# A change to a kernel

A Trainium2 kernel in raw Bass. Each change is traced through the code before it is run; then its result is given, and at the end why.

## The inputs

From the reference program:

~~~python
kernel_name = 'mk_early_fusion_embed_d1_tok_img2048_r4_a52673'
~~~

The reference program's inputs, by name, type and shape:

~~~text
x: float32 [16, 64, 64, 2]
x_txt: int32 [16, 128]
L0_tok_A: float32 [64, 64, 64, 2]
L0_tok_B: float32 [64, 64, 2]
L0_tok_log_dt: float32 [64, 1]
L0_txt_catid_time_matrix: float32 [168, 512]
L0_attn_W_in: float32 [2192, 512]
L0_attn_conv_w: float32 [1152, 4]
L0_attn_conv_b: float32 [1152]
L0_attn_dt_bias: float32 [16]
L0_attn_A_log: float32 [16]
L0_attn_D: float32 [16]
L0_attn_norm_w: float32 [1024]
L0_attn_W_out: float32 [512, 1024]
L0_ffn_gate_weight: float32 [32, 512]
L0_ffn_gate_up_proj: float32 [32, 384, 512]
L0_ffn_down_proj: float32 [32, 512, 192]
L0_ffn_similarity: float32 [32, 32]
~~~

## The kernel

This version passes the check below. Parts that the changes do not touch are left out, as marked.

~~~python
import concourse.bass as bass
from concourse import mybir
from contextlib import ExitStack
FP32 = mybir.dt.float32
BF16 = mybir.dt.bfloat16
I32 = mybir.dt.int32
U32 = mybir.dt.uint32
ALU = mybir.AluOpType
ACT = mybir.ActivationFunctionType
AX = mybir.AxisListType
P = 128
class Scope:
    def __init__(self, nc, ctx, tag):
        self.nc, self.ctx, self.tag = nc, ctx, tag
    def sb(self, name, shape, dt=FP32):
        return self.ctx.enter_context(self.nc.sbuf_tensor(f"{self.tag}_{name}", shape, dt))
    def bank(self, name, shape):
        return self.ctx.enter_context(self.nc.psum_tensor(f"{self.tag}_{name}", shape, FP32))
    def sem(self, name):
        return self.ctx.enter_context(self.nc.semaphore(f"{self.tag}_{name}"))
class Chain:
    def __init__(self, engine, sem):
        self.engine, self.sem, self.n = engine, sem, 0
    def mark(self, ins):
        ins.then_inc(self.sem, 1)
        self.n += 1
        return self.n
    def wait(self, n=None):
        self.engine.wait_ge(self.sem, self.n if n is None else n)
    def step(self, ins):
        self.mark(ins)
        self.wait()
    def restart(self):
        self.wait()
        self.engine.sem_clear(self.sem)
        self.n = 0
def wait_before(engine, sem, count):
    if not isinstance(count, int) or count > 0:
        engine.wait_ge(sem, count)
TOK_H, TOK_N, TOK_C, TOK_L = 64, 64, 16, 512
GH = 4
GROUPS = 2
TOK_ITERS = TOK_H // (GH * GROUPS)
VCOLS = 64
UROWS = TOK_L // VCOLS
NEUMANN = 4
R_DA, R_DAT, R_DB, R_POW, R_OUT = 4, 5, 6, 7, 16
ROUNDS = 17
def build_tokens(nc, d_u, d_v, d_b, d_c, d_ldt, d_h1):
    with ExitStack() as ctx:
# ... lines 51 to 85 left out
        ACT_N = len(act_rounds)
        dve_rounds = [r for r in range(ROUNDS) if r not in (R_DA, R_DAT, R_OUT)]
        DVE_N = len(dve_rounds)
        def act_before(r):
            return sum(q < r for q in act_rounds)
        def dve_before(r):
            return sum(q < r for q in dve_rounds)
        with nc.Block() as block:
            @block.sync
            def _(sp):
                sp.dma_start(b_all[:], d_b).then_inc(params_in, 16)
                sp.dma_start(c_all[:], d_c).then_inc(params_in, 16)
                sp.dma_start(hdt[:], d_ldt).then_inc(params_in, 16)
                with sp.Fori(0, TOK_ITERS) as i:
                    sp.wait_ge(raw_used, i * GROUPS)
                    sp.dma_start(u_raw[:], d_u[:, bass.ds(i * (GROUPS * GH), GROUPS * GH), :]).then_inc(raw_in, 16)
                    sp.dma_start(v_raw[:], d_v[:, bass.ds(i * (GROUPS * GH), GROUPS * GH), :]).then_inc(raw_in, 16)
                for g in range(GROUPS):
                    sp.wait_ge(out_done[g], 16 * TOK_ITERS)
            @block.gpsimd
            def _(pool):
# ... lines 107 to 121 left out
                with pool.Fori(0, TOK_ITERS) as i:
                    pool.wait_ge(raw_in, i * 32 + 32)
                    for g in range(GROUPS):
# ... lines 125 to 131 left out
                        own.mark(nc.gpsimd.tensor_tensor(v_raw[:, g * GH:(g + 1) * GH, :], v_raw[:, g * GH:(g + 1) * GH, :], hd, ALU.mult))
                        own.wait(own.n - 1)
                        own.mark(nc.gpsimd.tensor_tensor(x[:, g], u_raw[:, g * GH:(g + 1) * GH, :], su, ALU.mult))
                        own.wait(own.n - 1)
                        own.mark(nc.gpsimd.tensor_tensor(xt[:, g], v_raw[:, g * GH:(g + 1) * GH, :], sv, ALU.mult))
                        own.wait(own.n)
                        pool.sem_inc(raw_used, 1)
                        nc.gpsimd.tensor_tensor(f[:, g], x[:, g], idb, ALU.add).then_inc(x_ready[g], 1)
# ... lines 140 to 214 left out
            def _(act):
                act.wait_ge(params_in, 48)
                act.wait_ge(consts, 8)
                nc.scalar.activation(hdt[:], hdt[:], ACT.Exp).then_inc(hdt_done, 1)
                act.wait_ge(hdt_done, 1)
                nc.scalar.mul(hdt[:], hdt[:], 0.5).then_inc(hdt_done, 1)
# ... lines 221 to 237 left out
D = 512
KD = D // P
SLOTS = 168
SEQ_TOK, SEQ_TXT = 64, 128
SEQ = SEQ_TOK + SEQ_TXT
BATCH = 16
D_IN = 1024
MI = D_IN // P
NH, HP, NS = 16, 64, 64
TAPS = 4
PAD = TAPS - 1
COL_Z, COL_X, COL_B = 0, D_IN, 2 * D_IN
COL_DT, COL_C = COL_B + NS, COL_B + NS + NH
PROJ = COL_C + NS
TB, TC = MI, MI + 1
EPS = 1e-5
E, TOPK, PRIM = 32, 8, 4
SEC = TOPK - PRIM
TOKENS = BATCH * SEQ
ROWS = TOKENS + P
XW = D + E
EXP_TILES = TOKENS // P
SLOT_COLS = E * EXP_TILES + 1
PAIRS = BATCH // 2
def row_chunks(n, size):
    return [(a, min(size, n - a)) for a in range(0, n, size)]
def build_table(nc, win, d_win, d_cat, d_ptab, d_ztab):
    parts = row_chunks(SLOTS, P)
    chunks = row_chunks(PROJ, D)
    with ExitStack() as ctx:
# ... lines 268 to 300 left out
        with nc.Block() as block:
            @block.sync
            def _(sp):
                for n, (a, k) in enumerate(parts):
                    sp.dma_start(cat[0:k, n], d_cat[a:a + k, :]).then_inc(cat_in, 16)
                sp.dma_start(win[:], d_win.rearrange("(k p) n -> p k n", p=P)).then_inc(win_in, 16)
                for n, (a, k) in enumerate(parts):
                    sp.wait_ge(probs_done, n + 1)
                    sp.dma_start(d_ptab[a:a + k, :], ex[0:k, n]).then_inc(stored, 16)
                for n, (a, k) in enumerate(parts):
                    sp.wait_ge(z_read, (n + 1) * len(chunks))
                    sp.dma_start(d_ztab[a:a + k, :], zt[0:k, n]).then_inc(stored, 16)
                sp.wait_ge(stored, 64)
            @block.gpsimd
            def _(pool):
                nc.gpsimd.memset(ident[:], 0.0).then_inc(consts, 1)
                nc.gpsimd.memset(mhalf[:], -0.5).then_inc(consts, 1)
                pool.wait_ge(consts, 2)
                nc.gpsimd.affine_select(out=ident[:], in_=ident[:], compare_op=ALU.not_equal, fill=1.0,
                                        base=0, pattern=[[-1, P]], channel_multiplier=1).then_inc(consts, 1)
                for n, (a, k) in enumerate(parts):
                    pool.wait_ge(ve_done, n + 1)
                    nc.gpsimd.tensor_tensor(rstd[0:k, n:n + 1], ve[0:k, n:n + 1], mhalf[0:k, n:n + 1],
                                            ALU.pow).then_inc(rstd_done, 1)
            @block.scalar
            def _(act):
                for n, (a, k) in enumerate(parts):
                    act.wait_ge(nmx_done, n + 1)
                    nc.scalar.activation(ex[0:k, n], cat[0:k, n], ACT.Exp, bias=nmx[0:k, n:n + 1],
                                         accum_out=sm[0:k, n:n + 1]).then_inc(ex_done, 1)
                for n, (a, k) in enumerate(parts):
                    act.wait_ge(t_done, n + 1)
                    nc.scalar.copy(xnt[:, :, a:a + k], (ps_t, ps_t2)[n][:, :, 0:k]).then_inc(xnt_done, 1)
            @block.vector
            def _(dve):
                own = Chain(dve, dve_own)
                for n, (a, k) in enumerate(parts):
                    dve.wait_ge(cat_in, 32)
                    nc.vector.tensor_reduce(nmx[0:k, n:n + 1], cat[0:k, n], AX.X, ALU.max, negate=True).then_inc(nmx_done, 1)
                for n, (a, k) in enumerate(parts):
                    dve.wait_ge(ex_done, n + 1)
# ... lines 342 to 376 left out
RING = 3
PROJ_TILES = ([(COL_B, NS + NH, TB), (COL_C, NS, TC)] + [(COL_X + m * P, P, m) for m in range(MI)]
              + [(COL_Z + m * P, P, m) for m in range(MI)])
CONV_TILES = [TB, TC] + list(range(MI))
N_PROJ, N_CONV = len(PROJ_TILES), len(CONV_TILES)
N_XT = 2 * 2 * 2
N_Y = 2 * MI // 2
N_WO = 3
USES_DVE = N_XT + N_Y + N_WO
USES = N_PROJ + USES_DVE
Q_ROWS, Q_EXP, Q_ONE_HOTS, Q_SIM = (3, 4, 5), 7, 13, 15
EARLY = 6
S0 = P
S1 = SEQ - S0
def build_layer(nc, win, macc, a):
    with ExitStack() as ctx:
# ... lines 393 to 425 left out
        dtn = s.sb("dtn", [NH, 2, SEQ])
# ... lines 427 to 429 left out
        m0 = s.sb("m0", [P, 2, NH, SEQ])
# ... lines 431 to 454 left out
        oh = s.sb("oh", [P, 3, TOPK, E])
# ... lines 456 to 462 left out
        pos = s.sb("pos", [P, 3, E])
        posk = s.sb("posk", [P, 3, TOPK])
# ... lines 465 to 497 left out
        nax_done = s.sem("nax_done")
        sp_done = s.sem("sp_done")
# ... lines 500 to 537 left out
        scat = s.sem("scat")
        dve_own = s.sem("dve_own")
        act_own = s.sem("act_own")
        N_PAR = 13
        with nc.Block() as block:
            @block.sync
            def _(sp):
# ... lines 545 to 556 left out
                def load_tokens(i):
                    src = bass.AP(a["h1"].tensor, i * (2 * TOK_H * VCOLS),
                                  [[VCOLS, P], [TOK_C * TOK_H * VCOLS, UROWS], [1, VCOLS]])
                    sp.dma_start(hin[:].rearrange("p (i j) -> p i j", j=VCOLS), src).then_inc(tok_in, 16)
                def store_rows(k):
                    sp.wait_ge(x2_done, k * 3 + 3)
                    for b in range(2):
                        sp.dma_start(a["out"][bass.ds(k * (2 * SEQ) + b * SEQ, SEQ_TOK), :],
                                     hres[b * SEQ_TOK:(b + 1) * SEQ_TOK, 0]).then_inc(h_out, 16)
                        sp.dma_start(a["out"][bass.ds(k * (2 * SEQ) + b * SEQ + SEQ_TOK, SEQ_TXT), :],
                                     hres[:, 1 + b]).then_inc(h_out, 16)
                def store_routed(k):
                    sp.wait_ge(mk_done, k + 1)
                    for b in range(2):
                        sp.dma_start(a["xg"][bass.ds(k * (2 * SEQ) + b * SEQ, SEQ_TOK), :],
                                     x2[b * SEQ_TOK:(b + 1) * SEQ_TOK, 0]).then_inc(x2_out, 16)
                        sp.dma_start(a["xg"][bass.ds(k * (2 * SEQ) + b * SEQ + SEQ_TOK, SEQ_TXT), :],
                                     x2[:, 1 + b]).then_inc(x2_out, 16)
                def pair(i, first=False, last=False):
                    if not first:
                        store_rows(i - 1)
                    sp.wait_ge(td_in_done, i + 1)
                    sp.dma_start(a["cum"].rearrange("b h t -> h b t"), td_in[0:NH]).then_inc(cum_out, 16)
                    sp.wait_ge(cum_out, i * 16 + 16)
                    for b in range(2):
                        sp.dma_start(m0[:, b], a["cum"][b:b + 1].rearrange("b h t -> b (h t)").to_broadcast([P, NH * SEQ]).rearrange("p (h t) -> p h t", h=NH)).then_inc(cum_in, 16)
                        sp.dma_start(m1[:, b], a["cum"][b:b + 1, :, S0:SEQ].to_broadcast([S1, NH, S1])).then_inc(cum_in, 16)
                    if not first:
                        store_routed(i - 1)
                    if not last:
                        sp.wait_ge(xn_done, i + 1)
                        sp.wait_ge(hin_copied, i + 1)
                        load_tokens(i + 1)
# ... lines 590 to 595 left out
                store_routed(PAIRS - 1)
                sp.wait_ge(h_out, PAIRS * 64)
                sp.wait_ge(x2_out, PAIRS * 64)
            @block.gpsimd
            def _(pool):
# ... lines 601 to 633 left out
                def gather_rows(dst, table, index, b, sem):
                    off = bass.IndirectOffsetOnAxis(ap=index[:, b:b + 1], axis=0)
                    pool.indirect_dma_start(out=dst, out_offset=None, in_=a[table], in_offset=off,
                                            bounds_check=SLOTS - 1).then_inc(sem, 16)
                def next_tokens(i):
                    own.step(nc.gpsimd.tensor_copy(txt_n[:], txt[:, bass.ds(i * 2, 2)]))
                    wait_before(pool, ring_pe, i * USES - USES_DVE)
                    own.step(nc.gpsimd.tensor_tensor(txt_z[:], txt_n[:], zero_i[:], ALU.add))
                    for b in range(2):
                        gather_rows(zt[:, b], "ztab", txt_z, b, gat_z)
                    pool.wait_ge(ve_done, i + 1)
                    nc.gpsimd.tensor_tensor(rstd1[:], ve1[:], mhalf[:, 0:1], ALU.pow).then_inc(rstd_done, 1)
                def fill_lists(k):
                    pool.wait_ge(slot_done, k + 1)
                    own.step(nc.gpsimd.tensor_tensor(slotf[:], posk[:], on[:], ALU.add))
                    own.step(nc.gpsimd.tensor_copy(slot[:], slotf[:]))
                    for j in range(3):
                        for c in range(TOPK):
                            pool.indirect_dma_start(
                                out=a["slots"], out_offset=bass.IndirectOffsetOnAxis(ap=slot[:, j, c:c + 1], axis=0),
                                in_=toki[:, j:j + 1], in_offset=None,
                                bounds_check=P * SLOT_COLS - 1, oob_is_err=False).then_inc(scat, 16)
                def pair(i, first=False, last=False):
                    own.mark(nc.gpsimd.tensor_copy(txt_p[:], txt[:, bass.ds(i * 2, 2)]))
                    wait_before(pool, h_out, i * 64)
                    pool.wait_ge(tok_in, i * 16 + 16)
                    nc.gpsimd.tensor_tensor(hres[:, 0], hin[:], ones[:, 0:1].to_broadcast([P, D]), ALU.mult).then_inc(hin_copied, 1)
                    own.wait()
                    for b in range(2):
                        gather_rows(hres[:, 1 + b], "ptab", txt_p, b, gat_p)
                    if not first:
                        fill_lists(i - 1)
                    if not last:
                        next_tokens(i + 1)
                    pool.wait_ge(ssv_done, i + 1)
                    nc.gpsimd.tensor_tensor(rr[:], ssv[:], mhalf[:], ALU.pow).then_inc(rr_done, 1)
                    pool.wait_ge(ve2_done, i + 1)
                    nc.gpsimd.tensor_tensor(rstd[:], ve[:], mhalf[:], ALU.pow).then_inc(rstd2_done, 1)
                    own.restart()
                next_tokens(0)
                pair(0, first=True)
                with pool.Fori(1, PAIRS - 1) as i:
                    pair(i)
                pair(PAIRS - 1, last=True)
                fill_lists(PAIRS - 1)
                pool.wait_ge(scat, PAIRS * 3 * TOPK * 16)
            @block.scalar
            def _(act):
                act.wait_ge(par_in, N_PAR * 16)
                nc.scalar.activation(ea[:], ea[:], ACT.Exp).then_inc(w_done, 1)
                own = Chain(act, act_own)
                def routed_rows(k, j):
                    act.wait_ge(x2tr_done, k * 3 + j + 1)
                    nc.scalar.copy(x2t[:, j % 2], ps_tr[:]).then_inc(x2t_done, 1)
                def router_exp(k):
                    act.wait_ge(lgs_done, k + 1)
                    nc.scalar.activation(lg[:], lg[:], ACT.Exp).then_inc(lge_done, 1)
                def one_hots(k):
                    act.wait_ge(oht_pe, k + 1)
                    nc.scalar.copy(oht, ps_q[:]).then_inc(oht_done, 1)
                def projected(i, q):
                    act.wait_ge(ring_pe, i * USES + q + 1)
                    return ring[q % RING][:, 0:2 * SEQ].rearrange("p (b t) -> p b t", b=2)
                def z_silu(i, n):
                    nc.scalar.activation(zs[:, n], projected(i, 2 + MI + n), ACT.Silu).then_inc(ring_act, 1)
                def x_silu(i, n):
                    m = CONV_TILES[n]
                    k = P if m < MI else NS
                    act.wait_ge(conv_done, i * N_CONV + n + 1)
                    nc.scalar.activation(xa[0:k, m], xa[0:k, m], ACT.Silu).then_inc(silu_done, 1)
                def pair(i, first=False):
                    act.wait_ge(tr_done, i + 1)
                    nc.scalar.copy(xnt[:], ps_tr[:]).then_inc(xnt_done, 1)
                    for q in range(2 + MI):
                        _, w, m = PROJ_TILES[q]
                        k = min(w, P) if m < MI else NS
                        bank = projected(i, q)
                        if m == TB:
                            nc.scalar.copy(dtr[:], bank[NS:NS + NH]).then_inc(dtr_done, 1)
                        nc.scalar.copy(xr[0:k, m, :, PAD:PAD + SEQ], bank[0:k])
                        nc.scalar.activation(xa[0:k, m], bank[0:k], ACT.Identity, bias=cb[0:k, m:m + 1],
                                             scale=cw[0:k, m, TAPS - 1:TAPS]).then_inc(ring_act, 1)
                        if q == 3:
                            act.wait_ge(nax_done, i + 1)
                            own.step(nc.scalar.activation(dtn[:], dtn[:], ACT.Exp))
                            nc.scalar.activation(dtn[:], dtn[:], ACT.Ln, bias=1.0).then_inc(sp_done, 1)
                        if not first and q in Q_ROWS:
                            routed_rows(i - 1, Q_ROWS.index(q))
                        if not first and q == Q_EXP:
                            router_exp(i - 1)
                    for n in range(EARLY):
                        z_silu(i, n)
                        if not first and 2 + MI + n == Q_ONE_HOTS:
                            one_hots(i - 1)
                        x_silu(i, n)
                    for n in range(EARLY, MI):
                        z_silu(i, n)
                    act.wait_ge(cum_in, i * 64 + 64)
                    act.wait_ge(td_done, i + 1)
                    for b in range(2):
                        for h in range(NH):
                            nc.scalar.activation(m0[:, b, h], m0[:, b, h], ACT.Exp, bias=td[:, b, 0, h:h + 1], scale=-1.0)
                            last = nc.scalar.activation(m1[:, b, h], m1[:, b, h], ACT.Exp, bias=td[0:S1, b, 1, h:h + 1], scale=-1.0)
                        last.then_inc(e_done, 1)
                    for n in range(EARLY, N_CONV):
                        x_silu(i, n)
                    act.wait_ge(y_done, i * 2 + 2)
                    nc.scalar.activation(xa[:, 0:MI].rearrange("p m b t -> p m (b t)"), yb[:], ACT.Square).then_inc(sq_done, 1)
                    act.wait_ge(ss_done, i + 1)
                    nc.scalar.copy(ss_row[:], ps_c[0:1, 0:3 * P]).then_inc(row_done, 1)
                    own.restart()
# ... lines 745 to 752 left out
            def _(pe):
# ... lines 754 to 756 left out
                def ring_wait(i, u):
                    v = u - RING
                    if v < 0:
                        if not isinstance(i, int) or i > 0:
                            use = max(w for w in range(USES) if w % RING == u % RING)
                            pe.wait_ge(ring_dve, i * USES_DVE + (use + 1 - USES))
                    elif v < N_PROJ:
                        pe.wait_ge(ring_act, i * N_PROJ + v + 1)
                    else:
                        pe.wait_ge(ring_dve, i * USES_DVE + v - N_PROJ + 1)
                def routed_rows(k, j):
                    pe.wait_ge(x2_done, k * 3 + j + 1)
                    for t in range(KD):
                        last = tr(ps_tr[:, t], x2[:, j, t * P:(t + 1) * P], ident[:])
                    last.then_inc(x2tr_done, 1)
                def router_logits(k, j):
                    if j == 0:
                        pe.wait_ge(ssv_done, k + 1)
                    pe.wait_ge(x2t_done, k * 3 + j + 1)
                    for t in range(KD):
                        last = mm(ps_g[:, 0, j * E:(j + 1) * E], x2t[:, j % 2, t], gate[:, t], start=t == 0, stop=t == KD - 1)
                    last.then_inc(lg_pe, 1)
                def one_hots(k):
                    pe.wait_ge(oh_done, k + 1)
                    for j in range(3):
                        last = tr(ps_q[:, j], oh[:, j, PRIM:TOPK].rearrange("p k e -> p (k e)"), ident[:])
                    last.then_inc(oht_pe, 1)
                def similarities(k):
                    pe.wait_ge(oht_done, k + 1)
                    for j in range(3):
                        last = mm(ps_q[:, j], oht[:, j], sim4[:], start=True, stop=True)
                    last.then_inc(sim_pe, 1)
                def places(k):
                    pe.wait_ge(mk_done, k + 1)
                    for j in range(3):
                        mm(ps_pos[:, j], lower[:], mk[:, j], start=True, stop=False)
                        for q in range(j):
                            mm(ps_pos[:, j], ones_b[:], mk[:, q], start=False, stop=False)
                        last = mm(ps_pos[:, j], ones_b[:], macc[:], start=False, stop=True)
                    last.then_inc(pos_pe, 1)
                def pair(i, first=False):
                    pe.wait_ge(xn_done, i + 1)
                    for t in range(KD):
                        last = tr(ps_tr[:, t], xn[:, t * P:(t + 1) * P], ident[:])
                    last.then_inc(tr_done, 1)
                    pe.wait_ge(xnt_done, i + 1)
                    for q, (col, w, m) in enumerate(PROJ_TILES):
                        ring_wait(i, q)
                        if q == 9:
                            pe.wait_ge(td_in_done, i + 1)
                        bank = ring[q % RING][0:w, 0:2 * SEQ].rearrange("p (b t) -> p b t", b=2)
                        for t in range(KD):
                            mm(bank[:, :, 0:SEQ_TOK], win[:, t, col:col + w],
                               xnt[:, t].rearrange("p (b t) -> p b t", b=2), start=t == 0, stop=t == KD - 1)
                        if q == 0:
                            pe.wait_ge(gat_z, i * 32 + 32)
                        for b in range(2):
                            last = tr(bank[:, b, SEQ_TOK:SEQ], zt[:, b, col:col + w], ident[:])
                        last.then_inc(ring_pe, 1)
                        if q == 9:
                            for b in range(2):
                                tr(ps_tr[:, 0, b * 48:(b + 1) * 48], td_in[:, b, 0:S0], ident[0:48, 0:48])
                                last = tr(ps_tr[0:S1, 1, b * 48:(b + 1) * 48], td_in[:, b, S0:SEQ], ident[0:48, 0:48])
                            last.then_inc(td_tr, 1)
                        if not first and q - 1 in Q_ROWS:
                            router_logits(i - 1, Q_ROWS.index(q - 1))
                        if not first and q in Q_ROWS:
                            routed_rows(i - 1, Q_ROWS.index(q))
                        if not first and q == Q_ONE_HOTS:
                            one_hots(i - 1)
                        if not first and q == Q_SIM:
                            similarities(i - 1)
                    pe.wait_ge(silu_done, i * N_CONV + 2)
# ... lines 830 to 834 left out
                    def x_transposes(half, u):
                        for b in range(2):
                            for part, (t0, n) in enumerate(((0, S0), (S0, S1))):
                                if part == 0:
                                    ring_wait(i, u)
                                    ring_wait(i, u + 1)
                                for m in range(4):
                                    last = tr(ring[u % RING][0:n, m * P:(m + 1) * P], xa[:, half * 4 + m, b, t0:t0 + n], ident[:])
                                last.then_inc(ring_pe, 1)
                                u += 1
                        return u
# ... lines 846 to 889 left out
                for j in range(3):
                    routed_rows(PAIRS - 1, j)
                    router_logits(PAIRS - 1, j)
                one_hots(PAIRS - 1)
                similarities(PAIRS - 1)
                places(PAIRS - 1)
            @block.vector
            def _(dve):
                v = nc.vector
                own = Chain(dve, dve_own)
                dve.wait_ge(par_in, N_PAR * 16)
                dve.wait_ge(consts, 1)
                v.tensor_tensor(wout[:], wout[:], nw[:].unsqueeze(2).to_broadcast([P, MI, D]), ALU.mult).then_inc(w_done, 1)
                dve.wait_ge(w_done, 2)
                pk = prod.rearrange("p (j k e) -> p (j k) e", k=TOPK, e=E)
                ohk = oh[:].rearrange("p j k e -> p (j k) e")
                def new_tokens(i):
                    dve.wait_ge(tok_in, i * 16 + 16)
                    own.step(v.bn_stats(st[:], hin[:]))
                    own.step(v.bn_aggr(mv1[:], st[:]))
                    v.tensor_scalar(ve1[:], mv1[:, 1:2], EPS, None, ALU.add).then_inc(ve_done, 1)
                def norm_tokens(i):
                    dve.wait_ge(rstd_done, i + 1)
                    wait_before(dve, tr_done, i)
                    v.tensor_scalar(xn[:], hin[:], mv1[:, 0:1], rstd1[:], ALU.subtract, ALU.mult).then_inc(xn_done, 1)
                def routed_rows(k):
                    dve.wait_ge(rstd2_done, k + 1)
                    wait_before(dve, x2_out, k * 64)
                    for j in range(3):
                        v.tensor_scalar(x2[:, j, 0:D], hres[:, j], mv[:, j, 0:1], rstd[:, j:j + 1], ALU.subtract, ALU.mult).then_inc(x2_done, 1)
                def router_choices(k):
                    dve.wait_ge(lg_pe, k * 3 + 3)
                    lgp = ps_g[:, 0, 0:3 * E].rearrange("p (j e) -> p j e", e=E)
                    own.step(v.tensor_reduce(mx[:], lgp, AX.X, ALU.max))
                    v.tensor_tensor(lg[:], lgp, mx[:].unsqueeze(2).to_broadcast([P, 3, E]), ALU.subtract).then_inc(lgs_done, 1)
                    dve.wait_ge(lge_done, k + 1)
                    own.step(v.tensor_reduce(sm[:], lg[:], AX.X, ALU.add))
                    own.step(v.reciprocal(sm[:], sm[:]))
                    own.step(v.tensor_tensor(lg[:], lg[:], sm[:].unsqueeze(2).to_broadcast([P, 3, E]), ALU.mult))
                    for j in range(3):
                        own.step(v.max(top[:, j], lg[:, j]))
                        own.mark(v.max_index(topi[:, j], top[:, j], lg[:, j]))
                    own.step(v.tensor_reduce(sm[:], top[:], AX.X, ALU.add))
                    own.step(v.tensor_copy(topf[:], topi[:]))
                    own.step(v.tensor_scalar(sm[:], sm[:], 1e-12, None, ALU.max))
                    own.step(v.reciprocal(sm[:], sm[:]))
                    own.step(v.tensor_tensor(wts[:], top[:], sm[:].unsqueeze(2).to_broadcast([P, 3, TOPK]), ALU.mult))
                    iot = iota_e[:].unsqueeze(1).to_broadcast([P, 3 * TOPK, E])
                    v.tensor_tensor(oh[:].rearrange("p j k e -> p (j k) e"), iot,
                                    topf[:].rearrange("p j k -> p (j k)").unsqueeze(2).to_broadcast([P, 3 * TOPK, E]),
                                    ALU.is_equal).then_inc(oh_done, 1)
                    dve.wait_ge(oh_done, k + 1)
                def router_weights(k):
                    dve.wait_ge(sim_pe, k + 1)
                    own.step(v.tensor_copy(simr.rearrange("p j k e -> p j (k e)"), ps_q[:]))
                    pr = prod[:, 0:SEC * PRIM * E].rearrange("p (a b e) -> p a b e", a=SEC, b=PRIM)
                    for j in range(3):
                        own.step(v.tensor_tensor(pr, simr[:, j].unsqueeze(2).to_broadcast([P, SEC, PRIM, E]),
                                                 oh[:, j, 0:PRIM].unsqueeze(1).to_broadcast([P, SEC, PRIM, E]), ALU.mult))
                        own.step(v.tensor_reduce(sims[:, j], pr, AX.X, ALU.add))
                    own.step(v.tensor_reduce(best[:], sims[:], AX.X, ALU.max))
                    own.step(v.tensor_tensor(take[:], sims[:], best[:].unsqueeze(3).to_broadcast([P, 3, SEC, PRIM]), ALU.is_equal))
                    own.step(v.tensor_scalar(rem[:], best[:], 0.5, None, ALU.is_ge))
                    own.step(v.tensor_scalar(on[:, :, PRIM:TOPK], rem[:], -1.0, 1.0, ALU.mult, ALU.add))
                    for q in range(PRIM):
                        own.step(v.tensor_tensor(take[:, :, :, q], take[:, :, :, q], rem[:], ALU.mult))
                        own.step(v.tensor_tensor(rem[:], rem[:], take[:, :, :, q], ALU.subtract))
                    own.step(v.tensor_tensor(take[:], take[:], wts[:, :, PRIM:TOPK].unsqueeze(3).to_broadcast([P, 3, SEC, PRIM]), ALU.mult))
                    own.step(v.tensor_reduce(moved[:], take[:].rearrange("p j s q -> p j q s"), AX.X, ALU.add))
                    own.step(v.tensor_tensor(wts[:, :, 0:PRIM], wts[:, :, 0:PRIM], moved[:], ALU.add))
                    own.step(v.tensor_tensor(wts[:, :, PRIM:TOPK], wts[:, :, PRIM:TOPK], on[:, :, PRIM:TOPK], ALU.mult))
                    own.step(v.tensor_scalar(on[:], wts[:], 0.0, None, ALU.is_gt))
                    def per_choice(vals):
                        return vals.rearrange("p j k -> p (j k)").unsqueeze(2).to_broadcast([P, 3 * TOPK, E])
                    own.step(v.tensor_tensor(pk, ohk, per_choice(wts[:]), ALU.mult))
                    own.step(v.tensor_reduce(x2[:, :, D:XW], prod.rearrange("p (j k e) -> p j e k", k=TOPK, e=E), AX.X, ALU.add))
                    v.tensor_scalar(mk[:], x2[:, :, D:XW], 0.0, None, ALU.is_gt).then_inc(mk_done, 1)
                def router_places(k):
                    dve.wait_ge(pos_pe, k + 1)
                    dve.wait_ge(mk_done, k + 1)
                    own.step(v.tensor_copy(pos[:], ps_pos[:]))
                    for j in range(3):
                        own.step(v.tensor_tensor(macc[:], macc[:], mk[:, j], ALU.add))
                    for j in range(3):
                        own.step(v.tensor_tensor(pk[:, j * TOPK:(j + 1) * TOPK], oh[:, j], pos[:, j].unsqueeze(1).to_broadcast([P, TOPK, E]), ALU.mult))
                    own.step(v.tensor_reduce(posk[:].rearrange("p j k -> p (j k)"), pk, AX.X, ALU.add))
                    wait_before(dve, scat, k * (3 * TOPK * 16))
                    own.step(v.tensor_copy(posi[:], posk[:]))
                    own.step(v.tensor_scalar(posi[:], posi[:], 7, None, ALU.arith_shift_right))
                    own.step(v.tensor_copy(hif[:], posi[:]))
                    own.step(v.tensor_scalar(posk[:], posk[:], float(SLOT_COLS), None, ALU.mult))
                    own.step(v.scalar_tensor_tensor(posk[:], hif[:], -float(P * SLOT_COLS - 1), posk[:], ALU.mult, ALU.add))
                    own.step(v.scalar_tensor_tensor(posk[:], topf[:], float(EXP_TILES), posk[:], ALU.mult, ALU.add))
                    own.mark(v.tensor_copy(toki[:], tokf[:]))
                    v.tensor_scalar(on[:], on[:], -1.0e6, 1.0e6, ALU.mult, ALU.add).then_inc(slot_done, 1)
                    own.step(v.tensor_scalar(tokf[:], tokf[:], float(2 * SEQ), None, ALU.add))
                def pair(i, first=False, last=False):
                    if not first:
                        routed_rows(i - 1)
                    dve.wait_ge(dtr_done, i + 1)
                    own.step(v.tensor_scalar(dtr[:], dtr[:], dtb[:], None, ALU.add))
                    own.step(v.tensor_scalar(dtn[:], dtr[:], -1.0, None, ALU.mult))
                    v.tensor_tensor(dtn[:], dtn[:], dtr[:], ALU.min).then_inc(nax_done, 1)
                    dve.wait_ge(nax_done, i + 1)
                    def conv(n0):
                        for k in reversed(range(TAPS - 1)):
                            for n in (n0, n0 + 1):
                                m = CONV_TILES[n]
                                r = P if m < MI else NS
                                src = xr[0:r, m, :, k:k + SEQ]
                                if k < TAPS - 2:
                                    own.wait(own.n if (k, n) == (0, n0 + 1) else own.n - 1)
                                ins = v.scalar_tensor_tensor(xa[0:r, m], src, cw[0:r, m, k:k + 1], xa[0:r, m], ALU.mult, ALU.add)
                                if k == 0:
                                    ins.then_inc(conv_done, 1)
                                else:
                                    own.mark(ins)
                    dve.wait_ge(ring_act, i * N_PROJ + 2)
                    conv(0)
                    dve.wait_ge(sp_done, i + 1)
                    own.step(v.scalar_tensor_tensor(td_in[32:48], dtr[:], 0.0, dtn[:], ALU.max, ALU.add))
                    own.step(v.tensor_scalar(dtr[:], td_in[32:48], ea[:], None, ALU.mult))
                    for b in range(2):
                        step = v.tensor_tensor_scan(td_in[0:NH, b], ones[0:NH], dtr[:, b], 0.0, ALU.mult, ALU.add)
                    step.then_inc(td_in_done, 1)
                    if not first:
                        router_choices(i - 1)
                    for n in range(2, EARLY, 2):
                        dve.wait_ge(ring_act, i * N_PROJ + n + 2)
# ... lines 1019 to 1026 left out
                    v.tensor_tensor(gm[0:S1, :, SEQ:SEQ + S1], ps_g[0:S1, :, SEQ:SEQ + S1],
                                    mask[0:S1, 0:S1].unsqueeze(1).to_broadcast([S1, 2, S1]), ALU.mult).then_inc(gm_done, 1)
                    def x_dt(half, u):
                        for b in range(2):
                            for part, n in enumerate((S0, S1)):
                                dve.wait_ge(ring_pe, i * USES + u + 1)
                                dts = td[0:n, b, part, 32 + half * 8:40 + half * 8].unsqueeze(2).to_broadcast([n, 8, HP])
                                v.tensor_tensor(xdt[0:n, b, part, half * 512:(half + 1) * 512].rearrange("p (h c) -> p h c", c=HP),
                                                ring[u % RING][0:n].rearrange("p (h c) -> p h c", c=HP), dts, ALU.mult).then_inc(ring_dve, 1)
                                u += 1
                        return u
# ... lines 1038 to 1043 left out
                    for b in range(2):
                        dve.wait_ge(e_done, i * 2 + b + 1)
                        v.scalar_tensor_tensor(m0[:, b], m0[:, b], 1.0, gm[:, b, 0:SEQ].unsqueeze(1).to_broadcast([P, NH, SEQ]),
                                               ALU.min, ALU.mult)
                        v.scalar_tensor_tensor(m1[:, b], m1[:, b], 1.0, gm[0:S1, b, SEQ:SEQ + S1].unsqueeze(1).to_broadcast([S1, NH, S1]),
                                               ALU.min, ALU.mult).then_inc(m_done, 1)
                        if b == 0:
                            u = x_dt(1, u)
                    if not first:
                        router_places(i - 1)
                    if not last:
                        new_tokens(i + 1)
                    for b in range(2):
                        for m2 in range(MI // 2):
                            dve.wait_ge(ring_pe, i * USES + u + 1)
                            for m in (2 * m2, 2 * m2 + 1):
# ... lines 1060 to 1063 left out
                            u += 1
                        dve.wait_ge(ring_dve, i * USES_DVE + u - N_PROJ)
                        v.tensor_tensor(yb[:, :, b * SEQ_TOK:(b + 1) * SEQ_TOK], xr[:, 0:MI, b, PAD:PAD + SEQ_TOK],
                                        zs[:, :, b, 0:SEQ_TOK], ALU.mult)
                        v.tensor_tensor(yb[:, :, (1 + b) * P:(2 + b) * P], xr[:, 0:MI, b, PAD + SEQ_TOK:PAD + SEQ],
                                        zs[:, :, b, SEQ_TOK:SEQ], ALU.mult).then_inc(y_done, 1)
                    dve.wait_ge(cols_done, i + 1)
                    v.tensor_scalar(ssv[:], ps_c[:, 3 * P:3 * P + 3], 1.0 / D_IN, EPS, ALU.mult, ALU.add).then_inc(ssv_done, 1)
                    if not last:
                        norm_tokens(i + 1)
                    dve.wait_ge(rr_done, i + 1)
                    dve.wait_ge(gat_p, i * 32 + 32)
                    dve.wait_ge(hin_copied, i + 1)
                    for j in range(3):
                        dve.wait_ge(ring_pe, i * USES + u + 1)
                        v.scalar_tensor_tensor(hres[:, j], ring[u % RING][:], rr[:, j:j + 1], hres[:, j], ALU.mult, ALU.add).then_inc(ring_dve, 1)
                        dve.wait_ge(ring_dve, i * USES_DVE + u - N_PROJ + 1)
                        own.mark(v.bn_stats(st[:], hres[:, j]))
                        own.wait()
                        own.step(v.bn_aggr(mv[:, j], st[:]))
                        u += 1
# ... lines 1085 to 1087 left out
                norm_tokens(0)
                pair(0, first=True)
                with dve.Fori(1, PAIRS - 1) as i:
                    pair(i)
                pair(PAIRS - 1, last=True)
                routed_rows(PAIRS - 1)
                router_choices(PAIRS - 1)
                router_weights(PAIRS - 1)
                router_places(PAIRS - 1)
                own.restart()
FF = 192
FH = FF // 2
ENTRIES = 256
F_COL, F_W, F_RING, F_CW = range(4)
W_RING = 4
W_DMAS = 2
assert TOKENS * TOPK // P + E + 4 <= ENTRIES
def build_tile_table(nc, macc, tab, thr, iters, d_tab):
    with ExitStack() as ctx:
# ... lines 1107 to 1132 left out
            def _(pool):
                nc.gpsimd.memset(ones_b[:], 1.0).then_inc(made, 1)
                nc.gpsimd.memset(one[:], 1.0).then_inc(made, 1)
                nc.gpsimd.iota(gf[:], pattern=[[P, 2]], base=-1, channel_multiplier=1,
                               allow_small_or_imprecise_dtypes=True).then_inc(made, 1)
            @block.tensor
            def _(pe):
                pe.wait_ge(made, 3)
                nc.tensor.matmul(ps[:], ones_b[:], macc[:], start=True, stop=True).then_inc(counted, 1)
# ... lines 1142 to 1176 left out
            def _(sp):
                sp.wait_ge(ready, 1)
                with nc.allow_non_contiguous_dma("1024 words of the tile table"):
                    for q in range(4):
                        sp.dma_start(d_tab[q:q + 1, :].rearrange("o (a p) -> p (o a)", p=P), fi[:, q]).then_inc(table_out, 16)
                sp.wait_ge(table_out, 64)
                sp.dma_start(tab[:], d_tab.rearrange("(o q) t -> o q t", o=1)).then_inc(table_in, 16)
                sp.wait_ge(table_in, 16)
# ... lines 1185 to 1220 left out
        def entry(eng, field, t, hi):
            return eng.value_load(tab[0:1, field, bass.ds(t, 1)], min_val=0, max_val=hi)
# ... lines 1223 to 1250 left out
                def gather(t, n):
                    col = entry(pool, F_COL, t, SLOT_COLS - 1)
                    own.step(nc.gpsimd.tensor_copy(idx_g[n][:], slots[:, bass.ds(col, 1)]))
                    pool.indirect_dma_start(out=xg[n][:], out_offset=None, in_=a["xg"],
                                            in_offset=bass.IndirectOffsetOnAxis(ap=idx_g[n][:, 0:1], axis=0),
                                            bounds_check=ROWS - 1).then_inc(gathered[n], 16)
                def scatter(t, n, y_count):
                    col = entry(pool, F_COL, t, SLOT_COLS - 1)
                    own.step(nc.gpsimd.tensor_copy(idx_t[:], slots[:, bass.ds(col, 1)]))
                    pool.wait_ge(y_dve, y_count)
                    own.step(nc.gpsimd.tensor_tensor(idx_s[n][:], idx_t[:], zero_i[:], ALU.add))
                    pool.indirect_dma_start(out=a["out"], out_offset=bass.IndirectOffsetOnAxis(ap=idx_s[n][:, 0:1], axis=0),
                                            in_=yy[n][:], in_offset=None, bounds_check=ROWS - 1,
                                            compute_op=ALU.add).then_inc(added[n], 16)
# ... lines 1265 to 1284 left out
            def _(act):
                iters_r = act.value_load(iters[0:1, 0:1], min_val=1, max_val=ENTRIES // 2 - 2)
                act.wait_ge(t_pe, 1)
                nc.scalar.copy(xt[0][:], ps_xt[:]).then_inc(xt_act, 1)
                with act.Fori(0, iters_r) as i:
                    for n in range(2):
                        act.wait_ge(up_pe, i * 2 + n + 1)
                        nc.scalar.activation(sl[n][:], ps_gu[n][:, 0:FF], ACT.Silu).then_inc(sl_act, 1)
                        act.wait_ge(t_pe, i * 2 + n + 2)
                        nc.scalar.copy(xt[1 - n][:], ps_xt[:]).then_inc(xt_act, 1)
# ... lines 1295 to 1322 left out
                def down(t, ht_count):
                    r = entry(pe, F_RING, t, W_RING - 1)
                    pe.wait_ge(ht_dve, ht_count)
                    for q in range(2):
                        last = mm(ps_y[:], ht[:, q], wd[:, bass.ds(r * 2 + q, 1)].rearrange("p o n -> p (o n)"), start=q == 0, stop=q == 1)
                    last.then_inc(down_pe, 1)
# ... lines 1329 to 1347 left out
INPUTS = ("tok_u", "tok_v", "tok_b", "tok_c", "tok_ldt", "win", "cat", "wout", "nw", "gate", "cw", "cb", "dcol",
          "dtb", "alog", "txt", "sim", "wgu", "wd")
def build(nc, a):
    def scratch(name, shape, dt=FP32):
        a[name] = nc.dram_tensor(f"scratch_{name}", shape, dt, kind="Internal").ap()
# ... lines 1353 to 1360 left out
    with nc.sbuf_tensor("macc", [P, E], BF16) as macc:
        with nc.sbuf_tensor("win_sb", [P, KD, PROJ], FP32) as win:
            build_table(nc, win, a["win"], a["cat"], a["ptab"], a["ztab"])
            build_layer(nc, win, macc, a)
        with (nc.sbuf_tensor("tile_tab", [1, 4, ENTRIES], I32) as tab, nc.sbuf_tensor("room", [1, E], I32) as thr,
              nc.sbuf_tensor("iters", [1, 1], I32) as iters):
            build_tile_table(nc, macc, tab, thr, iters, a["tab"])
            build_experts(nc, tab, thr, iters, a)
def kernel(**inputs):
# ... lines 1370 to 1373 left out
    def embedding(re, im):
        m = np.concatenate([np.concatenate([re, im], 2), np.concatenate([im, re], 2)], 1)
        return m.transpose(1, 0, 2)
# ... lines 1377 to 1388 left out
    arrays = {
# ... lines 1390 to 1393 left out
        "tok_ldt": np.tile(x["L0_tok_log_dt"].reshape(1, TOK_H), (P, 1)),
# ... lines 1395 to 1410 left out
    for name in INPUTS:
        v = np.ascontiguousarray(arrays[name])
        fed[f"in_{name}"] = v
        aps[name] = nc.dram_tensor(f"in_{name}", v.shape, mybir.dt.from_np(v.dtype), kind="ExternalInput").ap()
    aps["out"] = nc.dram_tensor("out_h", (ROWS, D), FP32, kind="ExternalOutput").ap()
# ... lines 1416 to 1419 left out
~~~

## The check

Each version is built for the chip and then run in the instruction-level simulator with its race detector on. The run must end, and the outputs must be finite and agree with the reference within bounds. A version can fail by a data race, a semaphore race, a deadlock, NaN or inf, wrong values, a read of memory that it has not written, or a refusal by the build. The simulator fills memory that was never written with NaN and refuses most reads of bytes that still belong to an earlier tile. The race detector takes semaphore waits and drains, with what follows from them, as order. Queue order serves between TensorE's matmuls and transposes, except in the row-tile case below; on another engine it does not order a compute instruction's write after an earlier compute instruction's read, whatever the distance. It also counts as data races, when nothing orders them, two engines on one PSUM bank and 32-partition quadrant, reads included; two matmuls from different row tiles of one tiling mode into one bank and quadrant; and two Pool instructions in which different Q7 cores both read or both write the same 16 partitions, the cores being counted from each operand's start partition. A wait on an engine's compute instruction covers its earlier compute instructions. Most reads of SBUF or PSUM bytes last written under another tensor's name are refused, padding included.

## Change 1, to the kernel above

~~~diff
--- before.py
+++ after.py
@@ -661,14 +661,14 @@
                     own.wait()
                     for b in range(2):
                         gather_rows(hres[:, 1 + b], "ptab", txt_p, b, gat_p)
-                    if not first:
-                        fill_lists(i - 1)
                     if not last:
                         next_tokens(i + 1)
                     pool.wait_ge(ssv_done, i + 1)
                     nc.gpsimd.tensor_tensor(rr[:], ssv[:], mhalf[:], ALU.pow).then_inc(rr_done, 1)
                     pool.wait_ge(ve2_done, i + 1)
                     nc.gpsimd.tensor_tensor(rstd[:], ve[:], mhalf[:], ALU.pow).then_inc(rstd2_done, 1)
+                    if not first:
+                        fill_lists(i - 1)
                     own.restart()
                 next_tokens(0)
                 pair(0, first=True)
@@ -713,14 +713,15 @@
                         nc.scalar.copy(xr[0:k, m, :, PAD:PAD + SEQ], bank[0:k])
                         nc.scalar.activation(xa[0:k, m], bank[0:k], ACT.Identity, bias=cb[0:k, m:m + 1],
                                              scale=cw[0:k, m, TAPS - 1:TAPS]).then_inc(ring_act, 1)
-                        if q == 3:
-                            act.wait_ge(nax_done, i + 1)
-                            own.step(nc.scalar.activation(dtn[:], dtn[:], ACT.Exp))
-                            nc.scalar.activation(dtn[:], dtn[:], ACT.Ln, bias=1.0).then_inc(sp_done, 1)
                         if not first and q in Q_ROWS:
                             routed_rows(i - 1, Q_ROWS.index(q))
-                        if not first and q == Q_EXP:
-                            router_exp(i - 1)
+                        if q == Q_EXP:
+                            act.wait_ge(nax_done, i + 1)
+                            own.mark(nc.scalar.activation(dtn[:], dtn[:], ACT.Exp))
+                            if not first:
+                                router_exp(i - 1)
+                            own.wait()
+                            nc.scalar.activation(dtn[:], dtn[:], ACT.Ln, bias=1.0).then_inc(sp_done, 1)
                     for n in range(EARLY):
                         z_silu(i, n)
                         if not first and 2 + MI + n == Q_ONE_HOTS:
@@ -802,7 +803,7 @@
                     pe.wait_ge(xnt_done, i + 1)
                     for q, (col, w, m) in enumerate(PROJ_TILES):
                         ring_wait(i, q)
-                        if q == 9:
+                        if q == Q_ONE_HOTS:
                             pe.wait_ge(td_in_done, i + 1)
                         bank = ring[q % RING][0:w, 0:2 * SEQ].rearrange("p (b t) -> p b t", b=2)
                         for t in range(KD):
@@ -813,7 +814,7 @@
                         for b in range(2):
                             last = tr(bank[:, b, SEQ_TOK:SEQ], zt[:, b, col:col + w], ident[:])
                         last.then_inc(ring_pe, 1)
-                        if q == 9:
+                        if q == Q_ONE_HOTS:
                             for b in range(2):
                                 tr(ps_tr[:, 0, b * 48:(b + 1) * 48], td_in[:, b, 0:S0], ident[0:48, 0:48])
                                 last = tr(ps_tr[0:S1, 1, b * 48:(b + 1) * 48], td_in[:, b, S0:SEQ], ident[0:48, 0:48])
@@ -901,6 +902,7 @@
                 dve.wait_ge(consts, 1)
                 v.tensor_tensor(wout[:], wout[:], nw[:].unsqueeze(2).to_broadcast([P, MI, D]), ALU.mult).then_inc(w_done, 1)
                 dve.wait_ge(w_done, 2)
+                pp = m0[:].rearrange("p b h t -> p (b h t)")[:, 0:3 * TOPK * E].rearrange("p (j e) -> p j e", e=E)
                 pk = prod.rearrange("p (j k e) -> p (j k) e", k=TOPK, e=E)
                 ohk = oh[:].rearrange("p j k e -> p (j k) e")
                 def new_tokens(i):
@@ -917,11 +919,12 @@
                     wait_before(dve, x2_out, k * 64)
                     for j in range(3):
                         v.tensor_scalar(x2[:, j, 0:D], hres[:, j], mv[:, j, 0:1], rstd[:, j:j + 1], ALU.subtract, ALU.mult).then_inc(x2_done, 1)
-                def router_choices(k):
+                def router_logits(k):
                     dve.wait_ge(lg_pe, k * 3 + 3)
                     lgp = ps_g[:, 0, 0:3 * E].rearrange("p (j e) -> p j e", e=E)
                     own.step(v.tensor_reduce(mx[:], lgp, AX.X, ALU.max))
                     v.tensor_tensor(lg[:], lgp, mx[:].unsqueeze(2).to_broadcast([P, 3, E]), ALU.subtract).then_inc(lgs_done, 1)
+                def router_choices(k):
                     dve.wait_ge(lge_done, k + 1)
                     own.step(v.tensor_reduce(sm[:], lg[:], AX.X, ALU.add))
                     own.step(v.reciprocal(sm[:], sm[:]))
@@ -958,6 +961,7 @@
                     own.step(v.tensor_reduce(moved[:], take[:].rearrange("p j s q -> p j q s"), AX.X, ALU.add))
                     own.step(v.tensor_tensor(wts[:, :, 0:PRIM], wts[:, :, 0:PRIM], moved[:], ALU.add))
                     own.step(v.tensor_tensor(wts[:, :, PRIM:TOPK], wts[:, :, PRIM:TOPK], on[:, :, PRIM:TOPK], ALU.mult))
+                    wait_before(dve, scat, k * (3 * TOPK * 16))
                     own.step(v.tensor_scalar(on[:], wts[:], 0.0, None, ALU.is_gt))
                     def per_choice(vals):
                         return vals.rearrange("p j k -> p (j k)").unsqueeze(2).to_broadcast([P, 3 * TOPK, E])
@@ -971,9 +975,8 @@
                     for j in range(3):
                         own.step(v.tensor_tensor(macc[:], macc[:], mk[:, j], ALU.add))
                     for j in range(3):
-                        own.step(v.tensor_tensor(pk[:, j * TOPK:(j + 1) * TOPK], oh[:, j], pos[:, j].unsqueeze(1).to_broadcast([P, TOPK, E]), ALU.mult))
-                    own.step(v.tensor_reduce(posk[:].rearrange("p j k -> p (j k)"), pk, AX.X, ALU.add))
-                    wait_before(dve, scat, k * (3 * TOPK * 16))
+                        own.step(v.tensor_tensor(pp[:, j * TOPK:(j + 1) * TOPK], oh[:, j], pos[:, j].unsqueeze(1).to_broadcast([P, TOPK, E]), ALU.mult))
+                    own.step(v.tensor_reduce(posk[:].rearrange("p j k -> p (j k)"), pp, AX.X, ALU.add))
                     own.step(v.tensor_copy(posi[:], posk[:]))
                     own.step(v.tensor_scalar(posi[:], posi[:], 7, None, ALU.arith_shift_right))
                     own.step(v.tensor_copy(hif[:], posi[:]))
@@ -1006,6 +1009,8 @@
                                     own.mark(ins)
                     dve.wait_ge(ring_act, i * N_PROJ + 2)
                     conv(0)
+                    if not first:
+                        router_logits(i - 1)
                     dve.wait_ge(sp_done, i + 1)
                     own.step(v.scalar_tensor_tensor(td_in[32:48], dtr[:], 0.0, dtn[:], ALU.max, ALU.add))
                     own.step(v.tensor_scalar(dtr[:], td_in[32:48], ea[:], None, ALU.mult))
@@ -1049,8 +1054,6 @@
                                                ALU.min, ALU.mult).then_inc(m_done, 1)
                         if b == 0:
                             u = x_dt(1, u)
-                    if not first:
-                        router_places(i - 1)
                     if not last:
                         new_tokens(i + 1)
                     for b in range(2):
@@ -1067,6 +1070,8 @@
                                         zs[:, :, b, 0:SEQ_TOK], ALU.mult)
                         v.tensor_tensor(yb[:, :, (1 + b) * P:(2 + b) * P], xr[:, 0:MI, b, PAD + SEQ_TOK:PAD + SEQ],
                                         zs[:, :, b, SEQ_TOK:SEQ], ALU.mult).then_inc(y_done, 1)
+                    if not first:
+                        router_places(i - 1)
                     dve.wait_ge(cols_done, i + 1)
                     v.tensor_scalar(ssv[:], ps_c[:, 3 * P:3 * P + 3], 1.0 / D_IN, EPS, ALU.mult, ALU.add).then_inc(ssv_done, 1)
                     if not last:
@@ -1091,6 +1096,7 @@
                     pair(i)
                 pair(PAIRS - 1, last=True)
                 routed_rows(PAIRS - 1)
+                router_logits(PAIRS - 1)
                 router_choices(PAIRS - 1)
                 router_weights(PAIRS - 1)
                 router_places(PAIRS - 1)
~~~

### Trace

1. Hunks, in the diff's order.
   - Pool `pair`: `fill_lists(i - 1)` moves from before `next_tokens(i + 1)` to after the `rstd2_done` increment. It touches `slotf`, `slot`, `posk`, `on`, `toki`, `slot_done`, `scat`.
   - Activation queue: the softplus pair on `dtn` moves from q == 3 to q == 7, with `router_exp` between Exp and Ln. It touches `dtn`, `lg`, `act_own`, `nax_done`, `sp_done`, `lge_done`.
   - PE: the `td_in` transposes into `ps_tr` and their wait move from q == 9 to q == 13.
   - DVE: new view `pp` over the first 768 elements per partition of `m0`; `router_places` uses it in place of `pk`.
   - DVE: `router_logits` is split out of `router_choices` and issued after `conv(0)`, before the `sp_done` wait. The tail has the extra call.
   - DVE: the `scat` wait moves from `router_places` into `router_weights`, before the full write of `on`.
   - DVE: `router_places(i - 1)` moves from before `new_tokens` to after the `y_done` increments.

2. Does the new Activation position deadlock? At pair 1, q == 7, ACT waits `nax_done` >= 2. DVE gives it after `dtr_done` 2, which comes at q == 0. `router_exp(0)` then waits `lgs_done` >= 1. DVE `router_logits(0)` waits `lg_pe` >= 3, incremented by PE at q == 6 after `x2t_done` 3, and ACT did that copy at q == 5. PE's q == 6 and q == 7 need `ring_act` for q == 3 and q == 4, already given. ACT then issues Ln, and DVE passes `sp_done`. The circle does not close.

3. Is Exp complete before Ln? `own.mark` makes n 1, and `own.wait()` waits for 1 before Ln. One mark per pair remains, so `restart` still waits 1 and clears. In pair 0 the `router_exp` is skipped with no effect on the count.

4. Can PE at q == 13 hang on `td_in_done`? It needs `ring_act` i*18+11, which is `z_silu(0)`, issued before any `x_silu`. `td_in_done` needs `sp_done`, issued by ACT at q == 7. DVE's `router_choices(i - 1)` follows, and needs `lge_done`, given before Ln. `one_hots` at q == 13 needs `oh_done` from that same routine. ACT's `one_hots` needs `x_silu(2)` behind it, thus `conv(2)`, whose `ring_act` n + 2 = 4 is early. The place where DVE waits `td_tr` is not printed; `td_tr` itself depends on no conv beyond `conv(0)`.

5. Is `ps_tr` free at q == 13? Its last writers were the routed rows at q = 3, 4, 5, and PE waited `x2t_done` k*3+3 at q == 6. The next write waits `xn_done`, or at the tail `x2_done`. In pair 0 PE has waited `xnt_done`. Free in both cases.

6. Does `router_logits` read `ps_g` while PE writes the bank? DVE reads it after `lg_pe` k*3+3. PE's later writes to `ps_g` come after its q == 13 wait on `td_in_done`, which DVE increments after both reads. `mx` is stepped before its use, and `lg` is handed to ACT by `lgs_done` and back by `lge_done`. At the tail `router_logits(7)` precedes `router_choices(7)`, as needed.

7. Is `pp` safe? `m0` is FP32 with 2*16*192 = 6144 elements per partition, and `pp` takes 3*8*32 = 768. PE reads `m0` for the y products, and DVE waits `ring_pe` for each y use before the new `router_places`. The `m0` multiplications precede `m_done`, which the products must have taken; those product lines are left out. The next foreign writer is SP's broadcast, after `td_in_done` of the next pair, a DVE increment later than `router_places`. It is written under the name `m0` before `tensor_reduce` reads it. Each multiply is stepped, so that use closes.

8. Does the later `ps_pos` read meet another engine? DVE waits `pos_pe` first. The call to `places` and the bank's allocation are not printed, so nothing is claimed. The next `places` waits `mk_done` of the next pair, which DVE increments after this read.

9. Which order did the old Pool position give on `on`? Pool reads it in `tensor_tensor(slotf[:], posk[:], on[:], ALU.add)`. In the old code `fill_lists(i - 1)` came before `next_tokens(i + 1)`, which ends in `rstd_done`. DVE waits that in `norm_tokens(i + 1)`, at the end of pair i. So the Pool read was ordered before everything DVE does in pair i + 1. The old `scat` wait was not what protected `on`.

10. What is left now? Take pair 1: Pool issues `rr_done`, `rstd2_done`, then `fill_lists(0)`. All its published increments of the pair precede the read of `on`, except `scat`. DVE begins pair 2 with `routed_rows(1)`, waiting `rstd2_done` >= 2, which precedes the read. `gat_z` for pair 2 was issued from `next_tokens(2)`, also before it.

11. Where does DVE next write `on`? In `router_weights(1)`, in pair 2, the line `own.step(v.tensor_scalar(on[:, :, PRIM:TOPK], rem[:], -1.0, 1.0, ALU.mult, ALU.add))` comes first. Only after the `take` loop, `moved` and the `wts` updates comes `wait_before(dve, scat, k * (3 * TOPK * 16))`, with k = 1 a wait for 384. That number is right for `fill_lists(0)`, 24 scatters of 16. The wait covers `tensor_scalar(on[:], wts[:], ...)`, but stands behind the write of columns 4 to 7. Pool reads all 8 columns.

12. Is there another path from Pool's read to that write? Candidates:
    - `hin_copied` 3, issued by Pool in pair 2: DVE waits it only before the `hres` updates, and SP before `load_tokens(3)`, after `store_routed(1)`, which needs `mk_done` 2, later than `router_weights(1)`.
    - `gat_p` of pair 2: waited near the pair's end.
    - `sim_pe` 2: PE took `oht_done`, `oh_done`, `xn_done` 3 and `gat_z` 96, all from before the Pool read or from engines with no later Pool edge.
    - `cum_in` and `e_done`: SP reaches `cum_in` from `td_in_done` and `x2_done`, and ACT gives `e_done` after `cum_in` and `td_done`.
    
    None carries it. The call site of `router_weights` lies in left-out DVE lines, but it must precede `mk_done`, and no printed Pool increment after `fill_lists(0)` can reach DVE by then. `slot_done` orders only DVE before Pool.

13. Do the other operands of `fill_lists` suffer? `posk` and `toki` are rewritten in `router_places(1)`, after the moved `scat` wait of the same k. `slot` and `slotf` are rewritten by Pool after `slot_done`, which follows that wait. Only `on` columns 4 to 7 are exposed. If DVE wrote first, Pool would add 0 or 1 instead of the 0 or 1e6 penalty, so the overlap matters.

14. Forecast: the dependencies close without a deadlock, and no operand is illegal. The riskier-looking alias `pp` is closed by the `ring_pe` waits. The partial write of `on` ahead of the `scat` wait is unordered against Pool's read from the previous pair, from pair 2 onward. Engine timing may separate them, but no semaphore does, so the race detector should report it first.

Verdict before the run: it fails with a data race (chance of passing: 7 in 100).

### Result

The version failed with a data race.

~~~text
RaceCondition: Single-core race (core 0)
WRITE(lay_on) without proper synchronization with prior op READ(lay_on) which is Pool instruction #155, but this WRITE is only synchronized with Pool instructions through #154.
Prior Instruction I-1388 :  PL TensorTensor wait:S[lay_slot_done]>=R[Pool_Pool___fori_1328_i_snap_1331] out=[dt.float32@lay_slotf_set:[[24, 128], [1, 24]]] in=[dt.float32@lay_posk_set:[[24, 128], [1, 24]], dt.float32@lay_on_set:[[24, 128], [1, 24]]] op=AluOpType.add  update:S[lay_pool_own]++1
Current Instruction I-3165 : DVE TensorScalarPtr wait:S[lay_dve_own]>=41 out=[dt.float32@lay_on_set+4:[[24, 128], [8, 3], [1, 4]]] in=[dt.float32@lay_rem_set:[[12, 128], [1, 12]], -1, 1] op0=AluOpType.mult reverse0=False op1=AluOpType.add reverse1=False apply_transpose=False is_tensor_scalar_addr=False is_scalar_tensor_tensor=False is_tensor_tensor_scan=False negate_second_output=False  update:S[lay_dve_own]++1
~~~

## Trying a fix

Step 11 found this fault. I-3165, writing lay_on from element 4 with pattern [8, 3], [1, 4], is its write of columns 4 to 7; I-1388, Pool instruction #155, is the `slotf` read. DVE is synchronized only through #154. The `scat` wait must precede that partial write.

~~~diff
--- before.py
+++ after.py
@@ -954,4 +954,5 @@
                     own.step(v.tensor_tensor(take[:], sims[:], best[:].unsqueeze(3).to_broadcast([P, 3, SEC, PRIM]), ALU.is_equal))
                     own.step(v.tensor_scalar(rem[:], best[:], 0.5, None, ALU.is_ge))
+                    wait_before(dve, scat, k * (3 * TOPK * 16))
                     own.step(v.tensor_scalar(on[:, :, PRIM:TOPK], rem[:], -1.0, 1.0, ALU.mult, ALU.add))
                     for q in range(PRIM):
@@ -962,5 +963,4 @@
                     own.step(v.tensor_tensor(wts[:, :, 0:PRIM], wts[:, :, 0:PRIM], moved[:], ALU.add))
                     own.step(v.tensor_tensor(wts[:, :, PRIM:TOPK], wts[:, :, PRIM:TOPK], on[:, :, PRIM:TOPK], ALU.mult))
-                    wait_before(dve, scat, k * (3 * TOPK * 16))
                     own.step(v.tensor_scalar(on[:], wts[:], 0.0, None, ALU.is_gt))
                     def per_choice(vals):
~~~

The scatters follow the `slotf` read through Pool's own steps, so a wait for their counts orders every later write of `on`, `posk` and `toki`. The count stays k * 384; for k = 1 it needs only `fill_lists(0)`, whose `slot_done` came in pair 1, so no circle arises. The remaining risk is a second fault that this race hid, likely around `ps_pos` or the `m0` alias, where lines are left out. Chance of passing: 86 in 100.

The patched version passed the check.

The pass confirms that the earlier `scat` wait orders the partial write of `on`, and that no fault the check finds was hidden behind it; the patched version was not run on a chip. It is a cure. Given up is the overlap of the partial write, the `take` loop and the `wts` updates with scatters still in flight. The wait serves `posk` and `toki` too, so the other printed writes need none. The forecast's likely second fault was a guess at left-out lines.

## Why change 1 failed

The deciding rule is that a write must be ordered after another engine's earlier read of the same bytes, by semaphore waits or drains and what follows from them. The message reports that this order is missing; the Trainium skill, in "Trainium Architecture — The Big Picture", calls unsynchronised concurrent access to the same memory a real hazard. Before the change, DVE's waits on `rr_done` and `rstd2_done` covered the read, because `fill_lists(i - 1)` stood before both increments. A chip has no order here either.

The trace in hindsight. The forecast before the first run was right, and by the real cause: steps 9 to 12, with step 11 deciding.

Recounted: 3 × 8 × 16 = 384 for k = 1, `gat_z` 2 × 32 + 32 = 96, and `m0` 2 × 16 × 192 = 6144 elements against 768 for `pp`.

Steps 4, 6, 7, 8 and 12 lean partly on left-out lines: the `td_tr` wait, PE's `ps_g` writes, the y products, the call of `places` and the call of `router_weights`. The patched version keeps the later softplus, the `pp` alias, the later `router_places` and the q == 13 transposes, so the simulator accepts them together.

To carry over. When a consumer block moves behind the increments that used to publish its reads, list every buffer it reads and find the first write of each on the other engine, partial writes included. Unless another path already orders that first write after the read, the replacing wait must stand before it, not merely before the full rewrite.
